# Attention stage: per-pass instruction order reworked on the Pool, Activation, Vector and Tensor engines of the embedding/attention/FFN kernel

A Trainium2 kernel in raw Bass, reviewed for correctness before it was run.

## The reference

~~~python
import numpy as np
import jax
import jax.numpy as jnp
def _softmax(x, axis=-1):
    return jax.nn.softmax(x, axis=axis)
def _gelu(x):
    return jax.nn.gelu(x, approximate=True)
def _silu(x):
    return jax.nn.silu(x)
def _sigmoid(x):
    return jax.nn.sigmoid(x)
def _layernorm(x, axis=-1, eps=1e-05):
    m = jnp.mean(x, axis=axis, keepdims=True)
    v = jnp.var(x, axis=axis, keepdims=True)
    return (x - m) / jnp.sqrt(v + eps)
def _scatter_add(tgt, idx, src, axis=0):
    return tgt.at[idx].add(src)
def _segment_sum(src, seg, n):
    return jax.ops.segment_sum(src, seg, n)
kernel_name = 'mk_early_fusion_embed_d1_tok_img768_r4_804004'
def setup_inputs(seed: int=0):
    np.random.seed(seed)
    _w = jnp.asarray
    def _rec_inputs():
        import jax
        import jax.numpy as jnp
        _rk = jax.random.key(seed)
        x = -0.00016672 + 0.999947 * jax.random.normal(jax.random.fold_in(_rk, 1), (64, 3, 64, 64), jnp.float32)
        x_txt = jax.random.randint(jax.random.fold_in(_rk, 51), (64, 77), 0, 30522, jnp.int32)
        mask_BS_i1_0 = jnp.where(jnp.ones((64, 77), dtype=bool), 1, 0).astype(jnp.int32)
        pos_BS = jnp.broadcast_to(jnp.arange(77, dtype=jnp.int32), (64, 77))
        mask_BS_i0_1 = jnp.where(jnp.ones((64, 77), dtype=bool), 0, 1).astype(jnp.int32)
        itok_BS_0_3 = jax.random.randint(jax.random.fold_in(_rk, 74), (64, 77), 0, 4, jnp.int32)
        itok_BS_0_9 = jax.random.randint(jax.random.fold_in(_rk, 75), (64, 77), 0, 10, jnp.int32)
        return (x, x_txt, mask_BS_i1_0, pos_BS, mask_BS_i0_1, itok_BS_0_3, itok_BS_0_9)
    x, x_txt, mask_BS_i1_0, pos_BS, mask_BS_i0_1, itok_BS_0_3, itok_BS_0_9 = _rec_inputs()
    def _L0_tok_setup():
        import jax, jax.numpy as jnp
        import numpy as np
        PATCH = 16
        EMB = 192
        key = jax.random.key(seed)
        k1, k2, k3 = jax.random.split(key, 3)
        x = jax.random.normal(k1, (64, 3, 96, 96), dtype=jnp.float32)
        in_dim = 3 * PATCH * PATCH
        W = jax.random.uniform(k2, (EMB, in_dim), dtype=jnp.float32, minval=-1.0, maxval=1.0) / np.sqrt(in_dim)
        b = jax.random.uniform(k3, (EMB,), dtype=jnp.float32, minval=-1.0, maxval=1.0) / np.sqrt(in_dim)
        return {'x': x, 'W': W, 'b': b}
    _L0_tok_all = _L0_tok_setup()
    _L0_tok_in = {k: v for k, v in _L0_tok_all.items() if k in ('W', 'b')}
    del _L0_tok_all
    def _L0_txt_setup():
        import jax, jax.numpy as jnp
        import numpy as np
        B, S, H = (64, 128, 192)
        VOCAB, MAX_POS, SF_LEVEL, N_ETYPES = (30522, 128, 4, 10)
        EPS = 1e-12
        def _layer_norm(x, gamma, beta):
            mu = jnp.mean(x, axis=-1, keepdims=True)
            var = jnp.mean(jnp.square(x - mu), axis=-1, keepdims=True)
            return (x - mu) * jax.lax.rsqrt(var + EPS) * gamma + beta
        key = jax.random.key(seed)
        ks = jax.random.split(key, 24)
        inp = {'input_ids': jax.random.randint(ks[0], (B, S), 0, VOCAB), 'token_type_ids': jax.random.randint(ks[1], (B, S), 0, 2), 'position_ids': jnp.broadcast_to(jnp.arange(S, dtype=jnp.int64 if jax.config.jax_enable_x64 else jnp.int32), (B, S)), 'match_entity': jax.random.randint(ks[2], (B, S), 0, 2), 'sf_entity': jax.random.randint(ks[3], (B, S), 0, SF_LEVEL), 'match_token': jax.random.randint(ks[4], (B, S), 0, 2), 'sf_token': jax.random.randint(ks[5], (B, S), 0, SF_LEVEL), 'etype_ids': jax.random.randint(ks[6], (B, S), 0, N_ETYPES), 'atype_ent_match': jax.random.randint(ks[7], (B, S), 0, 2), 'amatch_type': jax.random.randint(ks[8], (B, S), 0, 4), 'W_word': jax.random.normal(ks[9], (VOCAB, H), jnp.float32) * 0.02, 'W_type': jax.random.normal(ks[10], (2, H), jnp.float32) * 0.02, 'W_pos': jax.random.normal(ks[11], (MAX_POS, H), jnp.float32) * 0.02, 'W_match_ent': jax.random.normal(ks[12], (2, H), jnp.float32) * 0.02, 'W_sf_ent': jax.random.normal(ks[13], (SF_LEVEL, H), jnp.float32) * 0.02, 'W_match_tok': jax.random.normal(ks[14], (2, H), jnp.float32) * 0.02, 'W_sf_tok': jax.random.normal(ks[15], (SF_LEVEL, H), jnp.float32) * 0.02, 'W_etype': jax.random.normal(ks[16], (N_ETYPES, H), jnp.float32) * 0.02, 'W_atype_ent': jax.random.normal(ks[17], (2, H), jnp.float32) * 0.02, 'W_amatch': jax.random.normal(ks[18], (4, H), jnp.float32) * 0.02, 'ln_gamma': jnp.ones((H,), jnp.float32), 'ln_beta': jnp.zeros((H,), jnp.float32)}
        return inp
    _L0_txt_all = _L0_txt_setup()
    _L0_txt_in = {k: v for k, v in _L0_txt_all.items() if k in ('W_word', 'W_type', 'W_pos', 'W_match_ent', 'W_sf_ent', 'W_match_tok', 'W_sf_tok', 'W_etype', 'W_atype_ent', 'W_amatch', 'ln_gamma', 'ln_beta')}
    del _L0_txt_all
    def _L0_attn_setup():
        import jax, jax.numpy as jnp
        import numpy as np
        B, N, D = (4, 2048, 192)
        H, DH = (12, 64)
        INNER = H * DH
        key = jax.random.key(seed)
        k0, k1, k2 = jax.random.split(key, 3)
        return {'x': jax.random.normal(k0, (B, N, D), dtype=jnp.float32), 'w_qkv': jax.random.normal(k1, (D, INNER), dtype=jnp.float32) * 0.02, 'temp': jnp.ones((H, 1), dtype=jnp.float32), 'w_out': jax.random.normal(k2, (INNER, D), dtype=jnp.float32) * 0.02, 'b_out': jnp.zeros((D,), dtype=jnp.float32)}
    _L0_attn_all = _L0_attn_setup()
    _L0_attn_in = {k: v for k, v in _L0_attn_all.items() if k in ('w_qkv', 'temp', 'w_out', 'b_out')}
    del _L0_attn_all
    def _L0_ffn_setup():
        import jax, jax.numpy as jnp
        import numpy as np
        B, T, D = (2, 512, 192)
        S, R, M, K = (8, 16, 64, 4)
        H, G = (32, 64)
        def _ssinf3(x, P, C, W1, b1, W2, b2, G1, g1b, G2, g2b):
            shp = x.shape
            xf = x.reshape(-1, shp[-1])
            z = jnp.einsum('nd,sdr->nsr', xf, P)
            scores = jnp.einsum('nsr,smr->nsm', z, C)
            topv, topi = jax.lax.top_k(scores, K)
            w = jax.nn.softmax(topv, axis=-1)
            sidx = jnp.arange(S)[None, :, None]
            W1g = W1[sidx, topi]
            b1g = b1[sidx, topi]
            W2g = W2[sidx, topi]
            b2g = b2[sidx, topi]
            h = jax.nn.gelu(jnp.einsum('nsr,nskrh->nskh', z, W1g) + b1g)
            yl = jnp.einsum('nskh,nskhr->nskr', h, W2g) + b2g
            comb = jnp.einsum('nskr,nsk->nsr', yl, w)
            comb = comb.reshape(xf.shape[0], S * R)
            out = jax.nn.gelu(comb @ G1 + g1b) @ G2 + g2b
            return out.reshape(shp)
        key = jax.random.key(seed)
        k = jax.random.split(key, 8)
        rn = lambda kk, shape, s: jax.random.normal(kk, shape, dtype=jnp.float32) * s
        return {'x': rn(k[0], (B, T, D), 1.0), 'P': rn(k[1], (S, D, R), D ** (-0.5)), 'C': rn(k[2], (S, M, R), R ** (-0.5)), 'W1': rn(k[3], (S, M, R, H), R ** (-0.5)), 'b1': jnp.zeros((S, M, H), jnp.float32), 'W2': rn(k[4], (S, M, H, R), H ** (-0.5)), 'b2': jnp.zeros((S, M, R), jnp.float32), 'G1': rn(k[5], (S * R, G), (S * R) ** (-0.5)), 'g1b': jnp.zeros((G,), jnp.float32), 'G2': rn(k[6], (G, D), G ** (-0.5)), 'g2b': jnp.zeros((D,), jnp.float32)}
    _L0_ffn_all = _L0_ffn_setup()
    _L0_ffn_in = {k: v for k, v in _L0_ffn_all.items() if k in ('P', 'C', 'W1', 'b1', 'W2', 'b2', 'G1', 'g1b', 'G2', 'g2b')}
    del _L0_ffn_all
    return {'x': x, 'x_txt': x_txt, 'mask_BS_i1_0': mask_BS_i1_0, 'pos_BS': pos_BS, 'mask_BS_i0_1': mask_BS_i0_1, 'itok_BS_0_3': itok_BS_0_3, 'itok_BS_0_9': itok_BS_0_9, 'L0_tok_W': _L0_tok_in['W'], 'L0_tok_b': _L0_tok_in['b'], 'L0_txt_W_word': _L0_txt_in['W_word'], 'L0_txt_W_type': _L0_txt_in['W_type'], 'L0_txt_W_pos': _L0_txt_in['W_pos'], 'L0_txt_W_match_ent': _L0_txt_in['W_match_ent'], 'L0_txt_W_sf_ent': _L0_txt_in['W_sf_ent'], 'L0_txt_W_match_tok': _L0_txt_in['W_match_tok'], 'L0_txt_W_sf_tok': _L0_txt_in['W_sf_tok'], 'L0_txt_W_etype': _L0_txt_in['W_etype'], 'L0_txt_W_atype_ent': _L0_txt_in['W_atype_ent'], 'L0_txt_W_amatch': _L0_txt_in['W_amatch'], 'L0_txt_ln_gamma': _L0_txt_in['ln_gamma'], 'L0_txt_ln_beta': _L0_txt_in['ln_beta'], 'L0_attn_w_qkv': _L0_attn_in['w_qkv'], 'L0_attn_temp': _L0_attn_in['temp'], 'L0_attn_w_out': _L0_attn_in['w_out'], 'L0_attn_b_out': _L0_attn_in['b_out'], 'L0_ffn_P': _L0_ffn_in['P'], 'L0_ffn_C': _L0_ffn_in['C'], 'L0_ffn_W1': _L0_ffn_in['W1'], 'L0_ffn_b1': _L0_ffn_in['b1'], 'L0_ffn_W2': _L0_ffn_in['W2'], 'L0_ffn_b2': _L0_ffn_in['b2'], 'L0_ffn_G1': _L0_ffn_in['G1'], 'L0_ffn_g1b': _L0_ffn_in['g1b'], 'L0_ffn_G2': _L0_ffn_in['G2'], 'L0_ffn_g2b': _L0_ffn_in['g2b']}
def reference(x, x_txt, mask_BS_i1_0, pos_BS, mask_BS_i0_1, itok_BS_0_3, itok_BS_0_9, L0_tok_W, L0_tok_b, L0_txt_W_word, L0_txt_W_type, L0_txt_W_pos, L0_txt_W_match_ent, L0_txt_W_sf_ent, L0_txt_W_match_tok, L0_txt_W_sf_tok, L0_txt_W_etype, L0_txt_W_atype_ent, L0_txt_W_amatch, L0_txt_ln_gamma, L0_txt_ln_beta, L0_attn_w_qkv, L0_attn_temp, L0_attn_w_out, L0_attn_b_out, L0_ffn_P, L0_ffn_C, L0_ffn_W1, L0_ffn_b1, L0_ffn_W2, L0_ffn_b2, L0_ffn_G1, L0_ffn_g1b, L0_ffn_G2, L0_ffn_g2b):
    import jax
    import jax.numpy as jnp
    def _L0_tok_ref(x, W, b):
        import jax, jax.numpy as jnp
        import numpy as np
        PATCH = 16
        EMB = 192
        B, C, H, Wd = x.shape
        p = PATCH
        nH, nW = (H // p, Wd // p)
        x = x.reshape(B, C, nH, p, nW, p).transpose(0, 1, 3, 5, 2, 4)
        x = x.reshape(B, C * p * p, nH * nW).transpose(0, 2, 1)
        return jnp.einsum('bnd,ed->bne', x, W) + b
    def _L0_txt_ref(input_ids, token_type_ids, position_ids, match_entity, sf_entity, match_token, sf_token, etype_ids, atype_ent_match, amatch_type, W_word, W_type, W_pos, W_match_ent, W_sf_ent, W_match_tok, W_sf_tok, W_etype, W_atype_ent, W_amatch, ln_gamma, ln_beta):
        import jax, jax.numpy as jnp
        import numpy as np
        B, S, H = (64, 128, 192)
        VOCAB, MAX_POS, SF_LEVEL, N_ETYPES = (30522, 128, 4, 10)
        EPS = 1e-12
        def _layer_norm(x, gamma, beta):
            mu = jnp.mean(x, axis=-1, keepdims=True)
            var = jnp.mean(jnp.square(x - mu), axis=-1, keepdims=True)
            return (x - mu) * jax.lax.rsqrt(var + EPS) * gamma + beta
        emb = W_word[input_ids] + W_pos[position_ids] + W_type[(token_type_ids > 0).astype(jnp.int32)] + W_match_tok[match_token] + W_match_ent[match_entity] + W_sf_tok[sf_token] + W_sf_ent[sf_entity] + W_etype[etype_ids] + W_atype_ent[atype_ent_match]
        return _layer_norm(emb, ln_gamma, ln_beta)
    def _L0_attn_ref(x, w_qkv, temp, w_out, b_out):
        import jax, jax.numpy as jnp
        import numpy as np
        B, N, D = (4, 2048, 192)
        H, DH = (12, 64)
        INNER = H * DH
        b, n, _ = x.shape
        h = temp.shape[0]
        w = (x @ w_qkv).reshape(b, n, h, -1).transpose(0, 2, 1, 3)
        norm = jnp.sqrt(jnp.sum(w * w, axis=2, keepdims=True))
        w_normed = w / jnp.maximum(norm, 1e-12)
        logits = jnp.sum(w_normed * w_normed, axis=-1) * temp
        Pi = jax.nn.softmax(logits, axis=-1)
        Pi_norm = Pi / (jnp.sum(Pi, axis=-1, keepdims=True) + 1e-08)
        dots = jnp.einsum('bhn,bhnd->bhd', Pi_norm, w * w)[:, :, None, :]
        attn = 1.0 / (1.0 + dots)
        out = -(w * Pi[..., None]) * attn
        out = out.transpose(0, 2, 1, 3).reshape(b, n, -1)
        return out @ w_out + b_out
    def _L0_ffn_ref(x, P, C, W1, b1, W2, b2, G1, g1b, G2, g2b):
        import jax, jax.numpy as jnp
        import numpy as np
        B, T, D = (2, 512, 192)
        S, R, M, K = (8, 16, 64, 4)
        H, G = (32, 64)
        def _ssinf3(x, P, C, W1, b1, W2, b2, G1, g1b, G2, g2b):
            shp = x.shape
            xf = x.reshape(-1, shp[-1])
            z = jnp.einsum('nd,sdr->nsr', xf, P)
            scores = jnp.einsum('nsr,smr->nsm', z, C)
            topv, topi = jax.lax.top_k(scores, K)
            w = jax.nn.softmax(topv, axis=-1)
            sidx = jnp.arange(S)[None, :, None]
            W1g = W1[sidx, topi]
            b1g = b1[sidx, topi]
            W2g = W2[sidx, topi]
            b2g = b2[sidx, topi]
            h = jax.nn.gelu(jnp.einsum('nsr,nskrh->nskh', z, W1g) + b1g)
            yl = jnp.einsum('nskh,nskhr->nskr', h, W2g) + b2g
            comb = jnp.einsum('nskr,nsk->nsr', yl, w)
            comb = comb.reshape(xf.shape[0], S * R)
            out = jax.nn.gelu(comb @ G1 + g1b) @ G2 + g2b
            return out.reshape(shp)
        return _ssinf3(x, P, C, W1, b1, W2, b2, G1, g1b, G2, g2b)
    h = _L0_tok_ref(x, L0_tok_W, L0_tok_b)
    h = jnp.concatenate([h, _L0_txt_ref(x_txt, mask_BS_i1_0, pos_BS, mask_BS_i0_1, itok_BS_0_3, mask_BS_i1_0, itok_BS_0_3, itok_BS_0_9, mask_BS_i1_0, itok_BS_0_3, L0_txt_W_word, L0_txt_W_type, L0_txt_W_pos, L0_txt_W_match_ent, L0_txt_W_sf_ent, L0_txt_W_match_tok, L0_txt_W_sf_tok, L0_txt_W_etype, L0_txt_W_atype_ent, L0_txt_W_amatch, L0_txt_ln_gamma, L0_txt_ln_beta)], axis=1)
    h = h + _L0_attn_ref(_layernorm(h, axis=-1), L0_attn_w_qkv, L0_attn_temp, L0_attn_w_out, L0_attn_b_out)
    h = h + _L0_ffn_ref(_layernorm(h, axis=-1), L0_ffn_P, L0_ffn_C, L0_ffn_W1, L0_ffn_b1, L0_ffn_W2, L0_ffn_b2, L0_ffn_G1, L0_ffn_g1b, L0_ffn_G2, L0_ffn_g2b)
    return h
_drawn_inputs = setup_inputs
def setup_inputs(seed=0):
    import zlib
    import numpy as np
    out = dict(_drawn_inputs(seed))
    spreads = {'L0_txt_ln_gamma': (1.0, 0.2),
     'L0_txt_ln_beta': (0.0, 0.1),
     'L0_attn_temp': (1.0, 0.6),
     'L0_attn_b_out': (0.0, 0.1),
     'L0_ffn_b1': (0.0, 0.424),
     'L0_ffn_b2': (0.0, 0.279),
     'L0_ffn_g1b': (0.0, 0.1),
     'L0_ffn_g2b': (0.0, 0.1)}
    factors = {'L0_tok_b': 3.851, 'L0_attn_w_qkv': 8.0, 'L0_attn_w_out': 8.0}
    for name, (base, spread) in spreads.items():
        noise = np.random.default_rng([zlib.crc32(name.encode()), seed]).standard_normal(out[name].shape)
        drawn = base * np.exp(spread * noise) if base else spread * noise
        out[name] = jnp.asarray(drawn.astype(out[name].dtype))
    for name, factor in factors.items():
        out[name] = (out[name] * factor).astype(out[name].dtype)
    return out
~~~

## The kernel before

This version passed the check below.

Parts that the change does not touch are left out, as marked.

~~~python
from contextlib import ExitStack
import numpy as np
import concourse.bass as bass
from concourse import mybir
from concourse.alu_op_type import AluOpType as ALU
ACT = mybir.ActivationFunctionType
AX = mybir.AxisListType
F32 = mybir.dt.float32
BF16 = mybir.dt.bfloat16
I32 = mybir.dt.int32
B = 64
NI, NT = 16, 77
N = NI + NT
TOK = B * N
D = 192
D1 = D - 128
KIN = 768
KC = KIN // 128
JJ = 11
TT = 112
SMALL = 26
HEADS, DH = 12, 64
INNER = HEADS * DH
CH = INNER // 128
UB = 4
UT = UB * N
ST = 124
SUB = UT // ST
UNITS = B // UB
S, R, M, H, G = 8, 16, 64, 32, 64
E = S * M
TN = 496
TILES = TOK // TN
TSUB = TN // ST
EB, KH = M // 16, H // 8
PAIRS = S // 2
BLOCKS = 2 * EB
QUADS = BLOCKS * PAIRS
ZP = [0, 0, 0, 1, 1, 2]
WP = [0, 1, 2, 0, 1, 0]
ZROWS = 6 * R + 3
SENTINEL = -3.0e38
ARENA = 38000
CHOSEN = 3.0e38
EPS_TXT, EPS_LN = 1e-12, 1e-5
# ... lines 46 to 50 left out
def build(nc, t):
    with ExitStack() as ctx:
        def sem(name):
            return ctx.enter_context(nc.semaphore(name))
        def sb(name, shape, dt=F32):
            return ctx.enter_context(nc.sbuf_tensor(name, shape, dt))
        h0 = nc.dram_tensor("h0_scratch", (TOK, D), F32, kind="Internal").ap()
        h1d = nc.dram_tensor("h1_scratch", (TOK, D), F32, kind="Internal").ap()
        zq = nc.dram_tensor("z_parts", (3, S * R, TOK), BF16, kind="Internal").ap()
        bq = nc.dram_tensor("bias_codes", (S * R, TOK), F32, kind="Internal").ap()
        gq = nc.dram_tensor("gate_parts", (3, E, TOK), BF16, kind="Internal").ap()
# ... lines 62 to 70 left out
        class Carver:
            def __init__(self):
                self.at = 0
            def __call__(self, rows, shape, dt=F32):
                words = int(np.prod(shape)) * (2 if dt == BF16 else 4)
                words = -(-words // 4)
                ap = arena[0:rows, self.at:self.at + words]
# ... lines 78 to 86 left out
        banks = [ctx.enter_context(nc.psum_tensor(f"bank{i}", [128, 512], F32)) for i in range(2)]
        pair0 = ctx.enter_context(nc.psum_tensor("pair0", [128, 2, 512], F32))
        pair1 = ctx.enter_context(nc.psum_tensor("pair1", [128, 2, 512], F32))
        banks += [ctx.enter_context(nc.psum_tensor(f"bank{i}", [128, 512], F32)) for i in range(6, 8)]
# ... lines 91 to 137 left out
        mh2 = c2(ST, [SUB])
        x0 = c2(ST, [SUB, D])
        xr = c2(ST, [SUB, D])
        xb = c2(ST, [SUB, D])
        st = {k: c2(ST, [SUB, 6]) for k in "AG"}
        mv = {k: c2(ST, [SUB, 2]) for k in "AG"}
# ... lines 144 to 161 left out
        pi = c2(128, [N + 1])
        pss = c2(128, [1])
        pse = c2(128, [1])
        rsc = c2(128, [CH, UB])
        dots = c2(128, [CH, UB])
        dsc = c2(128, [CH, UB])
        dmi = c2(128, [CH, UB])
        natt = c2(128, [CH, UB])
        h1 = c2(ST, [SUB, D])
        zf = c2(128, [UT])
        zr = c2(128, [UT])
# ... lines 173 to 214 left out
        s_c2d = sem("attention_constants_dve")
        s_x0, s_xr, s_xb = sem("x0_loaded"), sem("residual_loaded"), sem("residual_biased")
        s_st = {k: sem(f"stats_{k}") for k in "AG"}
        s_mv = {k: sem(f"moments_{k}") for k in "AG"}
# ... lines 219 to 225 left out
        s_nm, s_inv, s_L = sem("norms_floored"), sem("norms_inverted"), sem("head_weights")
        s_lg, s_lt, s_lm, s_pe = sem("logits"), sem("logits_tempered"), sem("logits_max"), sem("logits_exp")
        s_pr, s_pi, s_ps, s_pse, s_pix = (sem("pi_recip"), sem("pi_made"), sem("pi_sum"), sem("pi_sum_eps"),
                                          sem("pi_complete"))
        s_pb = sem("pi_spread")
        s_wpi, s_rsc = sem("w_pi"), sem("pi_scale_copied")
        s_w2pi = sem("w2_pi")
        s_dt, s_ds, s_dm, s_na = sem("dots_summed"), sem("dots_scaled"), sem("dots_negated"), sem("neg_attn")
        s_o, s_hp, s_h1, s_h1d = sem("attended"), sem("out_product"), sem("h1_ready"), sem("h1_stored")
        s_z, s_zf, s_z1, s_zr, s_z2, s_z3, s_zd = (sem("z_product"), sem("z_copied"), sem("z_part1"), sem("z_rest"),
                                                   sem("z_part2"), sem("z_part3"), sem("z_stored"))
        s_sp, s_sc, s_v8, s_v4, s_mr = (sem("scores"), sem("scores_copied"), sem("top8"), sem("top4"),
# ... lines 238 to 250 left out
        def wait_apart(eng, *waits):
            held = [(sm, v if isinstance(v, int) else eng.to_reg(v)) for sm, v in waits]
            if any(not isinstance(v, int) for _, v in held):
                eng.wait_ge(s_const, 1)
            for sm, v in held:
                wait(eng, sm, v)
        gate_banks, code_bank, out_bank = banks[0:2], banks[3], banks[2]
        def gt_bank(s):
            return (banks[0], banks[1], pair1[:, 1])[s]
        def chunk(s, block, k):
            return (s * EB + block) * KH + k
# ... lines 262 to 284 left out
        def stage2_over(eng):
            wait(eng, s_h1d, 16 * UNITS)
            wait(eng, s_zd, 48 * UNITS)
            wait(eng, s_gd, 48 * UNITS)
# ... lines 289 to 291 left out
        def _(sp):
# ... lines 293 to 339 left out
            def load_x0(u):
                wait_apart(sp, (s_xn["A"], u))
                sp.dma_start(x0, h0_u[u]).then_inc(s_x0, 16)
            def load_xr(u):
                wait_apart(sp, (s_xb, u))
                sp.dma_start(xr, h0_u[u]).then_inc(s_xr, 16)
            def store_h1(u):
                wait_apart(sp, (s_h1, u + 1))
                sp.dma_start(h1_u[u], h1).then_inc(s_h1d, 16)
            def store_codes(u):
                wait_apart(sp, (s_z3, u + 1))
# ... lines 351 to 379 left out
            stage2_over(sp)
            def load_codes(tile, half):
                for i in range(6):
                    sp.dma_start(zst[R * i:R * i + R, half],
                                 zq_r[ZP[i], half, :, :, bass.ds(tile * TN, TN)]).then_inc(s_zl[half], 16)
            def load_gates(tile, q):
                for p in range(3):
# ... lines 387 to 435 left out
        def _(pool):
# ... lines 437 to 455 left out
            def gather(jj, par):
# ... lines 457 to 459 left out
                for bb in range(4):
                    p_.indirect_dma_start(
                        word[:, par, bb], None, t["w_word"],
                        bass.IndirectOffsetOnAxis(ap=wnow[:, par, bb:bb + 1], axis=0)).then_inc(s_word[par], 16)
            def text_rows(jj, par):
# ... lines 465 to 473 left out
                p_.tensor_tensor(tout[:, par], tmul, tbet.unsqueeze(1).to_broadcast([TT, 4, D]),
                                 ALU.add).then_inc(s_to, 1)
            def use_count(jj, par):
                if isinstance(jj, int):
# ... lines 478 to 541 left out
            pool.wait_ge(s_c2, 7)
            def rstd(k, u, eps):
                wait_apart(pool, (s_mv[k], u + 1), (s_xn[k], u))
                p_.tensor_scalar_add(ve[k], mv[k][:, :, 1], eps).then_inc(s_ve[k], 1)
# ... lines 546 to 553 left out
            def shift(u, s):
                wait(pool, s_v8, SUB * u + s + 1)
                wait(pool, s_se, SUB * u)
                p_.tensor_tensor(sd[:, s].rearrange("p (a b) -> p a b", a=S), sc[:, s, :, 0:M],
                                 v8[:, s, :, 0:1].to_broadcast([ST, S, M]), ALU.subtract).then_inc(s_sd, 1)
            def gates(u, s):
                wait(pool, s_gr, SUB * u + s + 1)
                wait(pool, s_gt, SUB * u)
                p_.tensor_tensor(gg[:, s].rearrange("p (a b) -> p a b", a=S),
                                 gu[:, s].rearrange("p (a b) -> p a b", a=S),
                                 gr[:, s].unsqueeze(2).to_broadcast([ST, S, M]), ALU.mult).then_inc(s_gg, 1)
            def gate_part3(u, s):
                wait(pool, s_g2, SUB * u + s + 1)
                p_.tensor_tensor(gh[:, 2, :, ST * s:ST * s + ST], grr[:, s],
                                 gh[:, 1, :, ST * s:ST * s + ST], ALU.subtract).then_inc(s_g3, 1)
            def w2_pi(u):
                for c in range(CH):
                    wait(pool, s_wpi, CH * u + c + 1)
                    p_.tensor_tensor(w2pi[:, c], wpi[:, c], wv[:, c], ALU.mult).then_inc(s_w2pi, 1)
            def attended(u, c):
                if c == 0:
                    wait(pool, s_na, u + 1)
                    wait(pool, s_w2pi, CH * (u + 1))
                o = wpi[:, c].rearrange("p (b n) -> p b n", b=UB)
                p_.tensor_tensor(o, o, natt[:, c].unsqueeze(2).to_broadcast([128, UB, N]), ALU.mult).then_inc(s_o, 1)
            def residual_biased(u):
                wait(pool, s_xr, 16 * (u + 1))
                wait(pool, s_h1, u)
                p_.tensor_tensor(xb, xr, bout.unsqueeze(1).to_broadcast([ST, SUB, D]), ALU.add).then_inc(s_xb, 1)
            def pass_pool(i):
                a, b, g = i, i - 1, i - 2
                if has(g):
                    rstd("G", g, EPS_LN)
                if has(b):
                    w2_pi(b)
                if has(g):
                    z_rest(g)
                for c in range(CH):
                    if has(b):
                        attended(b, c)
                    if has(g):
                        if c == 0:
                            shift(g, 0)
                        if c == 3:
                            shift(g, 1)
                if has(g):
                    z_part3(g)
                    gates(g, 0)
                    shift(g, 2)
                if has(b):
                    residual_biased(b)
                if has(g):
                    gates(g, 1)
                    gate_part3(g, 0)
                if has(a + 1):
                    rstd("A", a + 1, EPS_LN)
                if has(g):
                    gates(g, 2)
                    gate_part3(g, 1)
                    gate_part3(g, 2)
            pool.wait_ge(s_w2l, 16 * (6 + UB + S))
            rstd("A", 0, EPS_LN)
            for i in range(4):
                pass_pool(i)
            with pool.Fori(4, UNITS - 1) as i:
                pass_pool(i)
            for i in range(UNITS - 1, UNITS + 2):
                pass_pool(i)
            stage2_over(pool)
            p_.memset(zst[96:ZROWS], 1.0).then_inc(s_ones, 1)
            pool.wait_ge(s_ones, 1)
            p_.memset(y1[G:G + 1], 1.0).then_inc(s_ones, 1)
            with pool.Fori(0, TILES) as tile:
                wait_apart(pool, (s_comb, tile + 1), (s_bl, 16 * (tile + 1)))
                p_.tensor_tensor(code, comb, bias_t, ALU.add).then_inc(s_cb, 1)
        @block.scalar
        def _(act):
            a_ = nc.scalar
            for k in range(8):
                wait(act, s_ips, k + 1)
                wait(act, s_idma[k % 2], 16 * (k // 2))
                a_.copy(img[:, k % 2], banks[k % 2][:, 0:D]).then_inc(s_iev, 1)
                wait(act, s_iev, k + 1)
                act.dma_start(h0_b[8 * k:8 * k + 8, 0:NI, :], img[:, k % 2]).then_inc(s_idma[k % 2], 16)
            stage1_over(act)
            def xT(k, u):
                wait(act, s_tp[k], u + 1)
                a_.copy(xt0[k], banks[0][:, 0:UT])
                a_.copy(xt1[k], banks[1][0:D1, 0:UT]).then_inc(s_xt_[k], 1)
            def w_copy(u, c):
                wait(act, s_wp, CH * u + c + 1)
                wait(act, s_w2pi, CH * (u - 1) + c + 1)
# ... lines 646 to 657 left out
                wait(act, s_zd, 48 * u)
                wait(act, s_z3, u)
                a_.copy(zf, pair1[:, 1, 0:UT]).then_inc(s_zf, 1)
                a_.copy(zh[:, 0], pair1[:, 1, 0:UT]).then_inc(s_z1, 1)
            def z_part2(u):
                wait(act, s_zr, u + 1)
                a_.copy(zh[:, 1], zr).then_inc(s_z2, 1)
            def scores_copy(u, s):
                wait(act, s_sp, SUB * u + s + 1)
                wait(act, s_mr, SUB * u)
                wait(act, s_sd, SUB * u)
                a_.copy(sc[:, s, :, 0:M], banks[2][0:ST, :].rearrange("p (a b) -> p a b", a=S)).then_inc(s_sc, 1)
            def logits_exp(u):
                wait(act, s_lm, u + 1)
                a_.activation(pe_, lg, ACT.Exp, bias=nmax, accum_out=psm).then_inc(s_pe, 1)
            def scores_exp(u, s):
                wait(act, s_sd, SUB * u + s + 1)
                wait(act, s_gu, SUB * u)
                a_.activation(se[:, s], sd[:, s], ACT.Exp).then_inc(s_se, 1)
            def gate_part1(u, s):
                wait(act, s_gt, SUB * u + s + 1)
                if s == 0:
                    wait(act, s_gd, 48 * u)
                    wait(act, s_bp, u)
                a_.copy(gh[:, 0, :, ST * s:ST * s + ST],
                        gt_bank(s)[:, 0:4 * ST].rearrange("p (a b) -> p a b", a=4)).then_inc(s_g1, 1)
            def gate_part2(u, s):
                wait(act, s_grr, SUB * u + s + 1)
                a_.copy(gh[:, 1, :, ST * s:ST * s + ST], grr[:, s]).then_inc(s_g2, 1)
            def pass_act(i):
                a, g = i, i - 2
                if has(g - 1):
                    copy_bias(g - 1)
                if has(a):
                    xT("A", a)
                if has(g):
                    xT("G", g)
                if has(g):
                    z_copies(g)
                for c in range(CH):
                    if has(a):
                        w_copy(a, c)
                    if has(g):
                        if c < SUB:
                            scores_copy(g, c)
                        if c == 1:
                            z_part2(g)
                        if c == 3:
                            scores_exp(g, 0)
                if has(g):
                    scores_exp(g, 1)
                    scores_exp(g, 2)
                    gate_part1(g, 0)
                    gate_part2(g, 0)
                if has(a):
                    logits_exp(a)
                if has(g):
                    for s in range(1, SUB):
                        gate_part1(g, s)
                        gate_part2(g, s)
            for i in range(4):
                pass_act(i)
            with act.Fori(4, UNITS) as i:
                pass_act(i)
            for i in range(UNITS, UNITS + 2):
                pass_act(i)
# ... lines 724 to 755 left out
        def _(dve):
# ... lines 757 to 759 left out
            dve.wait_ge(s_tl, 16 * 7)
            v_.tensor_scalar(small_ids[0:2], small_ids[0:2], 0, None, ALU.is_gt).then_inc(s_cstd, 1)
            dve.wait_ge(s_cstd, 2)
            def onehots(jj, par):
                wait(dve, s_tps, jj - 1)
                v_.tensor_scalar(ohp[:, par].rearrange("p a b -> p (a b)"), pos_ids[:, bass.ds(jj * 448, 448)],
                                 iota_f, None, ALU.is_equal)
                v_.tensor_scalar(ohs[:, par].rearrange("p a b -> p (a b)"), small_ids[:, bass.ds(jj * 448, 448)],
                                 rowidx, None, ALU.is_equal).then_inc(s_oh, 1)
            def words(jj, par, base=0):
                wait(dve, s_tps, jj + 1)
                if isinstance(jj, int):
                    uses = jj // 2 + 1
                    wait(dve, s_word[par], 64 * uses + (16 if par == 0 else 0))
                else:
                    wait(dve, s_word[par], 32 * (jj - par) + 64 + (16 if par == 0 else 0))
                v_.tensor_tensor(emb[:, par].rearrange("p (a b) -> p a b", a=2),
                                 (pair0, pair1)[par][0:TT, :, 0:2 * D],
                                 word[:, par].rearrange("p (a b) d -> p a (b d)", a=2), ALU.add).then_inc(s_emb, 1)
                wait(dve, s_emb, jj + 1)
                for bb in range(4):
                    last = v_.bn_stats(tst[:, bb], emb[:, par, D * bb:D * bb + D])
                last.then_inc(s_tst, 1)
                wait_apart(dve, (s_tst, jj + 1))
                for bb in range(4):
                    last = v_.bn_aggr(tmv[:, bb], tst[:, bb])
                last.then_inc(s_tmv, 1)
            def normed(jj, par):
# ... lines 788 to 816 left out
            dve.wait_ge(s_w2l, 16 * (6 + UB + S))
            def bn_stats(k, u, src):
                for s in range(SUB):
                    last = v_.bn_stats(st[k][:, s], src[:, s])
                last.then_inc(s_st[k], 1)
            def bn_aggr(k, u):
                wait_apart(dve, (s_st[k], u + 1))
                for s in range(SUB):
                    last = v_.bn_aggr(mv[k][:, s], st[k][:, s])
                last.then_inc(s_mv[k], 1)
            def norm(k, u, src, s):
                if s == 0:
                    wait(dve, s_rs[k], u + 1)
# ... lines 830 to 833 left out
                    one.then_inc(s_xn[k], 1)
            def top(u, s):
                n = SUB * u + s
                wait_apart(dve, (s_sc, n + 1), (s_sd, n - s))
                for g in range(S):
                    last = v_.max(v8[:, s, g], sc[:, s, g, 0:M])
                last.then_inc(s_v8, 1)
                wait(dve, s_v8, n + 1)
                v_.tensor_copy(v4[:, s, :, 0:4], v8[:, s, :, 0:4]).then_inc(s_v4, 1)
                wait_apart(dve, (s_v4, n + 1))
                for g in range(S):
                    last = v_.match_replace(mr[:, s, g], v4[:, s, g], sc[:, s, g], CHOSEN)
                last.then_inc(s_mr, 1)
            def raw(u, s):
                n = SUB * u + s
                wait(dve, s_se, n + 1)
                wait(dve, s_mr, n + 1)
                wait(dve, s_gg, SUB * u)
                v_.scalar_tensor_tensor(out=gu[:, s].rearrange("p (a b) -> p a b", a=S), in0=mr[:, s, :, 0:M],
                                        scalar=CHOSEN, in1=se[:, s].rearrange("p (a b) -> p a b", a=S),
                                        op0=ALU.is_equal, op1=ALU.mult).then_inc(s_gu, 1)
                wait(dve, s_gu, n + 1)
                v_.tensor_reduce(gs[:, s], gu[:, s].rearrange("p (a b) -> p a b", a=S), AX.X, ALU.add).then_inc(s_gs, 1)
                wait(dve, s_gs, n + 1)
                v_.reciprocal(gr[:, s], gs[:, s]).then_inc(s_gr, 1)
            def rest(u, s):
                n = SUB * u + s
                wait(dve, s_g1, n + 1)
                wait(dve, s_g3, SUB * u)
                v_.tensor_tensor(grr[:, s], gt_bank(s)[:, 0:4 * ST].rearrange("p (a b) -> p a b", a=4),
                                 gh[:, 0, :, ST * s:ST * s + ST], ALU.subtract).then_inc(s_grr, 1)
            def start_pass(i):
                a, u, g = i, i - 1, i - 2
                if has(u):
                    wait(dve, s_pe, u + 1)
                    v_.reciprocal(prc, psm).then_inc(s_pr, 1)
                if has(g):
                    wait(dve, s_h1, g + 1)
                    bn_stats("G", g, h1)
                if has(u):
                    wait(dve, s_pr, u + 1)
                    v_.tensor_scalar(pi[:, 0:N], pe_, prc, None, ALU.mult).then_inc(s_pi, 1)
                if has(g):
                    bn_aggr("G", g)
                if has(a):
                    norm("A", a, x0, 0)
                if has(u):
                    wait(dve, s_pi, u + 1)
                    v_.tensor_reduce(pss, pi[:, 0:N], AX.X, ALU.add).then_inc(s_ps, 1)
                if has(a):
                    norm("A", a, x0, 1)
                if has(u):
                    wait(dve, s_ps, u + 1)
                    v_.tensor_scalar(pse, pss, 1e-8, None, ALU.add).then_inc(s_pse, 1)
                if has(a):
                    norm("A", a, x0, 2)
                if has(u):
                    wait(dve, s_pse, u + 1)
                    v_.reciprocal(pi[:, N:N + 1], pse).then_inc(s_pix, 1)
            def w_pi(u, c):
                wait(dve, s_pb, CH * u + c + 1)
                pb = pair0[:, c % 2, 0:UB * (N + 1)].rearrange("p (b n) -> p b n", b=UB)
                v_.tensor_tensor(wpi[:, c].rearrange("p (b n) -> p b n", b=UB),
                                 wv[:, c].rearrange("p (b n) -> p b n", b=UB), pb[:, :, 0:N],
                                 ALU.mult).then_inc(s_wpi, 1)
                v_.tensor_copy(rsc[:, c], pb[:, :, N]).then_inc(s_rsc, 1)
            def attn_dots(u, c):
                wait(dve, s_w2pi, CH * u + c + 1)
                v_.tensor_reduce(dots[:, c], w2pi[:, c].rearrange("p (b n) -> p b n", b=UB), AX.X,
                                 ALU.add).then_inc(s_dt, 1)
            def neg_attn(u):
                wait(dve, s_dt, CH * (u + 1))
                wait(dve, s_rsc, CH * (u + 1))
                v_.tensor_tensor(dsc, dots, rsc, ALU.mult).then_inc(s_ds, 1)
                wait(dve, s_ds, u + 1)
                v_.tensor_scalar(dmi, dsc, -1.0, -1.0, ALU.mult, ALU.add).then_inc(s_dm, 1)
                wait(dve, s_dm, u + 1)
                v_.reciprocal(natt, dmi).then_inc(s_na, 1)
            def head_weights(u):
                wait(dve, s_wsq, CH * (u + 1))
                v_.tensor_scalar(n2m, n2, 1e-24, None, ALU.max).then_inc(s_nm, 1)
                wait(dve, s_nm, u + 1)
                v_.reciprocal(inv, n2m).then_inc(s_inv, 1)
                wait(dve, s_inv, u + 1)
                for b in range(UB):
                    last = v_.tensor_tensor(lsel[:, b, :, 0:HEADS], maskh,
                                            inv[:, :, b:b + 1].to_broadcast([128, CH, HEADS]), ALU.mult)
                last.then_inc(s_L, 1)
            def logits_max(u):
                wait(dve, s_lg, u + 1)
                v_.tensor_scalar(lg, pair1[:, 0, 0:N], tempc, None, ALU.mult).then_inc(s_lt, 1)
                wait(dve, s_lt, u + 1)
                v_.tensor_reduce(nmax, lg, AX.X, ALU.max, negate=True).then_inc(s_lm, 1)
            def residual(u):
                wait(dve, s_hp, u + 1)
                wait(dve, s_xb, u + 1)
                wait(dve, s_h1d, 16 * u)
                v_.tensor_tensor(h1[:, 0:2], banks[3][0:ST, 0:2 * D].rearrange("p (a b) -> p a b", a=2),
                                 xb[:, 0:2], ALU.add)
                v_.tensor_tensor(h1[:, 2], banks[2][0:ST, 0:D], xb[:, 2], ALU.add).then_inc(s_h1, 1)
            def stats_a(u):
                wait(dve, s_x0, 16 * (u + 1))
                bn_stats("A", u, x0)
                bn_aggr("A", u)
            def pass_dve(i):
                a, b, g = i, i - 1, i - 2
                start_pass(i)
                if has(b):
                    w_pi(b, 0)
                    w_pi(b, 1)
                if has(g):
                    for s in range(SUB):
                        norm("G", g, h1, s)
                if has(b):
                    w_pi(b, 2)
                    w_pi(b, 3)
                    attn_dots(b, 0)
                    attn_dots(b, 1)
                    w_pi(b, 4)
                    w_pi(b, 5)
                    for c in range(2, CH):
                        attn_dots(b, c)
                    neg_attn(b)
                if has(g):
                    top(g, 0)
                    top(g, 1)
                    raw(g, 0)
                    top(g, 2)
                    raw(g, 1)
                if has(a):
                    head_weights(a)
                if has(g):
                    raw(g, 2)
                    rest(g, 0)
                if has(a + 1):
                    stats_a(a + 1)
                if has(a):
                    logits_max(a)
                if has(g):
                    rest(g, 1)
                    rest(g, 2)
                if has(b):
                    residual(b)
            stats_a(0)
            for i in range(4):
                pass_dve(i)
            with dve.Fori(4, UNITS - 1) as i:
                pass_dve(i)
            for i in range(UNITS - 1, UNITS + 2):
                pass_dve(i)
            stage2_over(dve)
            def gate_quad(tile, quad):
                wait(dve, s_hid, 2 * QUADS * tile + 2 * quad + 2)
                wait(dve, s_gb, QUADS * tile + quad + 1)
                block, j = divmod(quad, PAIRS)
                if j == 0:
                    wait(dve, s_code, QUADS * tile + PAIRS * (block - 1))
                v_.tensor_tensor(gated[:, block % 2, j], hid[:, quad % 4],
                                 gate_banks[quad % 2][:, 0:TN].unsqueeze(1).to_broadcast([128, KH, TN]),
                                 ALU.mult).then_inc(s_gat, 1)
            def add_out(tile, half, par):
                wait(dve, s_f2, 2 * tile + half + 1)
                if half == 0:
                    wait(dve, s_h1l, 16 * (tile + 1))
                    if isinstance(tile, int):
                        wait(dve, s_od[par], 16 * (tile // 2 + 1))
                    else:
                        wait(dve, s_od[par], 8 * (tile - par) + 16)
                v_.tensor_tensor(outt[:, par, 2 * half:2 * half + 2],
                                 out_bank[0:ST, 0:2 * D].rearrange("p (a b) -> p a b", a=2),
                                 h1t[:, 2 * half:2 * half + 2], ALU.add).then_inc(s_out, 1)
            def tile_dve(tile, par, first):
                for quad in range(QUADS):
                    gate_quad(tile, quad)
                    if not first:
                        for half in range(2):
                            if quad == OUT2_AT[half] + 1:
                                add_out(tile - 1, half, 1 - par)
            tile_dve(0, 0, True)
            with dve.Fori(0, (TILES - 2) // 2) as i:
# ... lines 1014 to 1019 left out
        def _(pe):
# ... lines 1021 to 1023 left out
            for k in range(8):
                wait(pe, s_iev, k - 1)
                for c in range(KC):
                    t_.matmul(banks[k % 2][:, 0:D], xt[:, c, 128 * k:128 * k + 128], wtok[:, c],
                              start=(c == 0), stop=False)
                t_.matmul(banks[k % 2][:, 0:D], ones_row, tokb, start=False, stop=True).then_inc(s_ips, 1)
            pe.wait_ge(s_tl, 16 * 7)
            def tables(jj, par):
# ... lines 1032 to 1047 left out
            def transposes(k, u, other_done):
                wait(pe, s_xn[k], u + 1)
                wait(pe, *other_done)
                for s in range(SUB):
                    t_.transpose(banks[0][:, ST * s:ST * s + ST], xn[k][:, s, 0:128], ident[0:ST, 0:ST])
                    last = t_.transpose(banks[1][0:D1, ST * s:ST * s + ST], xn[k][:, s, 128:D],
                                        ident[0:ST, 0:ST])
                last.then_inc(s_tp[k], 1)
            def w_product(u, c):
                if c == 0:
                    wait(pe, s_xt_["A"], u + 1)
                if c < 2:
                    wait(pe, s_rsc, CH * (u - 1) + 5 + c)
                else:
                    wait(pe, s_wsq, CH * u + c - 1)
                o = pair0[:, c % 2, 0:UT]
                t_.matmul(o, wq0[:, 128 * c:128 * c + 128], xt0["A"], start=True, stop=False)
                t_.matmul(o, wq1[:, 128 * c:128 * c + 128], xt1["A"], start=False, stop=True).then_inc(s_wp, 1)
            def bias(u):
                wait(pe, s_g3, SUB * (u + 1))
                wait(pe, s_lt, u + 3 if has(u + 2) else UNITS)
                for i in range(6):
                    for j in range(PAIRS):
                        mm = t_.matmul(pair1[32 * j:32 * j + 32, 0, 0:UT], b2p[:, j, WP[i]], gh[:, ZP[i], j],
                                       start=(i == 0), stop=(i == 5), skip_group_check=True)
                mm.then_inc(s_bp, 1)
            def z_product(u):
                wait(pe, s_xt_["G"], u + 1)
                wait(pe, s_grr, SUB * u)
                t_.matmul(pair1[:, 1, 0:UT], pz0, xt0["G"], start=True, stop=False)
                t_.matmul(pair1[:, 1, 0:UT], pz1, xt1["G"], start=False, stop=True).then_inc(s_z, 1)
            def scores(u, s):
                if s == 0:
                    wait(pe, s_zf, u + 1)
                    wait(pe, s_h1, u + 1)
                wait(pe, s_sc, SUB * u + s)
                t_.matmul(banks[2][0:ST, :], zf[:, ST * s:ST * s + ST], cbd, start=True, stop=True).then_inc(s_sp, 1)
            def logits(u):
                wait(pe, s_L, u + 1)
# ... lines 1087 to 1091 left out
                last.then_inc(s_lg, 1)
            def spread_pi(u, c):
                wait(pe, s_pix, u + 1)
                if c < 2:
                    wait(pe, s_wsq, CH * u + 5 + c)
                else:
                    wait(pe, s_rsc, CH * u + c - 1)
                for b in range(UB):
                    last = t_.matmul(pair0[:, c % 2, (N + 1) * b:(N + 1) * (b + 1)], headsel[:, b, c],
                                     pi, start=True, stop=True)
                last.then_inc(s_pb, 1)
            def gates_transposed(u, s):
                wait(pe, s_z1, u + 1)
                wait(pe, s_gg, SUB * u + s + 1)
                for q in range(4):
                    last = t_.transpose(gt_bank(s)[:, ST * q:ST * q + ST], gg[:, s, 128 * q:128 * q + 128],
                                        ident[0:ST, 0:ST])
                last.then_inc(s_gt, 1)
            def out_product(u, s):
                if s == 0:
                    wait(pe, s_o, CH * (u + 1))
                    wait(pe, s_h1, u)
                if s == 2:
                    wait(pe, s_sc, SUB * u)
                o = banks[3][0:ST, D * s:D * s + D] if s < 2 else banks[2][0:ST, 0:D]
                for c in range(CH):
                    last = t_.matmul(o, wpi[:, c, ST * s:ST * s + ST], wout[:, c], start=(c == 0), stop=(c == CH - 1))
                if s == 2:
                    last.then_inc(s_hp, 1)
            def pass_pe(i):
                a, b, g = i, i - 1, i - 2
                gates_read = (s_grr, SUB * (g - 1) + 2)
                if has(g - 1):
                    bias(g - 1)
                if has(a):
                    transposes("A", a, gates_read)
                if has(b):
                    for c in range(4):
                        spread_pi(b, c)
                if has(g):
                    transposes("G", g, (s_xt_["A"], a + 1) if has(a) else gates_read)
                if has(b):
                    spread_pi(b, 4)
                    spread_pi(b, 5)
                if has(g):
                    z_product(g)
                for c in range(CH):
                    if has(a):
                        w_product(a, c)
                    if has(g) and c < SUB:
                        scores(g, c)
                if has(b):
                    out_product(b, 0)
                if has(g):
                    gates_transposed(g, 0)
                if has(b):
                    out_product(b, 1)
                if has(a):
                    logits(a)
                if has(g):
                    gates_transposed(g, 1)
                if has(b):
                    out_product(b, 2)
                if has(g):
                    gates_transposed(g, 2)
            for i in range(4):
                pass_pe(i)
            with pe.Fori(4, UNITS) as i:
                pass_pe(i)
            for i in range(UNITS, UNITS + 2):
                pass_pe(i)
            bias(UNITS - 1)
            stage2_over(pe)
            pe.wait_ge(s_ones, 2)
            pe.wait_ge(s_w, 64)
            def hidden(tile, pair):
                block, j = divmod(pair // 2, PAIRS)
# ... lines 1169 to 1196 left out
            def out1(tile):
                wait(pe, s_cb, tile + 1)
                wait(pe, s_h1l, 16 * (tile + 1))
                t_.matmul(out_bank[0:G, 0:TN], g1w[:], code, start=True, stop=True).then_inc(s_f1, 1)
            def out2(tile, half):
                wait(pe, s_y1, tile + 1)
                if half == 1:
                    wait(pe, s_out, 2 * tile + 1)
                for k in range(2):
                    x = ST * (2 * half + k)
                    mm = t_.matmul(out_bank[0:ST, D * k:D * k + D], y1[:, x:x + ST], g2w[:],
                                   start=True, stop=True)
                mm.then_inc(s_f2, 1)
            def tile_pe(tile, first, last):
                for quad in range(QUADS):
# ... lines 1212 to 1227 left out
                    if not first:
                        if quad == OUT1_AT:
                            out1(tile - 1)
                        for half in range(2):
                            if quad == OUT2_AT[half]:
                                out2(tile - 1, half)
            spread(0, 0)
            for pair in range(3):
# ... lines 1236 to 1245 left out
def kernel(**inputs):
# ... lines 1247 to 1287 left out
    for name, v in arrays.items():
        v = np.ascontiguousarray(v)
        feed["in_" + name] = v
        t[name] = nc.dram_tensor("in_" + name, v.shape, mybir.dt.from_np(v.dtype), kind="ExternalInput").ap()
    t["out"] = nc.dram_tensor("out_h", (B, N, D), F32, kind="ExternalOutput").ap()
# ... lines 1293 to 1296 left out
~~~

## The change

The attention stage is software-pipelined over 16 units, with units a=i, b=i-1 and g=i-2 in flight in pass i. The change takes the softmax finish (`prc`, `pi`, `pss`, `pse`) and the "G" layer-norm statistics from the head of the next Vector pass and puts them at the tail of the current one, interleaved with the two halves of the residual so that dependent small ops do not stall each other. `rstd("G", ...)` moves to the end of the Pool pass to match. The Tensor engine then starts a pass with the first two `spread_pi` calls, and `transposes("A", ...)` and `xT("A", ...)` go ahead of the FFN bias work. The arithmetic is meant to be unchanged.

~~~diff
--- before.py
+++ after.py
@@ -581,10 +581,8 @@
                 wait(pool, s_h1, u)
                 p_.tensor_tensor(xb, xr, bout.unsqueeze(1).to_broadcast([ST, SUB, D]), ALU.add).then_inc(s_xb, 1)
             def pass_pool(i):
                 a, b, g = i, i - 1, i - 2
-                if has(g):
-                    rstd("G", g, EPS_LN)
                 if has(b):
                     w2_pi(b)
                 if has(g):
                     z_rest(g)
@@ -603,15 +601,17 @@
                 if has(b):
                     residual_biased(b)
                 if has(g):
                     gates(g, 1)
+                    gates(g, 2)
                     gate_part3(g, 0)
                 if has(a + 1):
                     rstd("A", a + 1, EPS_LN)
                 if has(g):
-                    gates(g, 2)
                     gate_part3(g, 1)
                     gate_part3(g, 2)
+                if has(b):
+                    rstd("G", b, EPS_LN)
             pool.wait_ge(s_w2l, 16 * (6 + UB + S))
             rstd("A", 0, EPS_LN)
             for i in range(4):
                 pass_pool(i)
@@ -685,12 +685,12 @@
                 wait(act, s_grr, SUB * u + s + 1)
                 a_.copy(gh[:, 1, :, ST * s:ST * s + ST], grr[:, s]).then_inc(s_g2, 1)
             def pass_act(i):
                 a, g = i, i - 2
+                if has(a):
+                    xT("A", a)
                 if has(g - 1):
                     copy_bias(g - 1)
-                if has(a):
-                    xT("A", a)
                 if has(g):
                     xT("G", g)
                 if has(g):
                     z_copies(g)
@@ -861,36 +861,32 @@
                 wait(dve, s_g1, n + 1)
                 wait(dve, s_g3, SUB * u)
                 v_.tensor_tensor(grr[:, s], gt_bank(s)[:, 0:4 * ST].rearrange("p (a b) -> p a b", a=4),
                                  gh[:, 0, :, ST * s:ST * s + ST], ALU.subtract).then_inc(s_grr, 1)
-            def start_pass(i):
-                a, u, g = i, i - 1, i - 2
-                if has(u):
-                    wait(dve, s_pe, u + 1)
+            def end_pass(a, b):
+                if has(a):
+                    wait(dve, s_pe, a + 1)
                     v_.reciprocal(prc, psm).then_inc(s_pr, 1)
-                if has(g):
-                    wait(dve, s_h1, g + 1)
-                    bn_stats("G", g, h1)
-                if has(u):
-                    wait(dve, s_pr, u + 1)
+                if has(b):
+                    residual(b, 0)
+                if has(a):
+                    wait(dve, s_pr, a + 1)
                     v_.tensor_scalar(pi[:, 0:N], pe_, prc, None, ALU.mult).then_inc(s_pi, 1)
-                if has(g):
-                    bn_aggr("G", g)
+                if has(b):
+                    residual(b, 1)
                 if has(a):
-                    norm("A", a, x0, 0)
-                if has(u):
-                    wait(dve, s_pi, u + 1)
+                    wait(dve, s_pi, a + 1)
                     v_.tensor_reduce(pss, pi[:, 0:N], AX.X, ALU.add).then_inc(s_ps, 1)
+                    wait(dve, s_ps, a + 1)
+                    v_.tensor_scalar(pse, pss, 1e-8, None, ALU.add).then_inc(s_pse, 1)
+                if has(b):
+                    wait(dve, s_h1, b + 1)
+                    bn_stats("G", b, h1)
                 if has(a):
-                    norm("A", a, x0, 1)
-                if has(u):
-                    wait(dve, s_ps, u + 1)
-                    v_.tensor_scalar(pse, pss, 1e-8, None, ALU.add).then_inc(s_pse, 1)
-                if has(a):
-                    norm("A", a, x0, 2)
-                if has(u):
-                    wait(dve, s_pse, u + 1)
+                    wait(dve, s_pse, a + 1)
                     v_.reciprocal(pi[:, N:N + 1], pse).then_inc(s_pix, 1)
+                if has(b):
+                    bn_aggr("G", b)
             def w_pi(u, c):
                 wait(dve, s_pb, CH * u + c + 1)
                 pb = pair0[:, c % 2, 0:UB * (N + 1)].rearrange("p (b n) -> p b n", b=UB)
                 v_.tensor_tensor(wpi[:, c].rearrange("p (b n) -> p b n", b=UB),
@@ -923,22 +919,26 @@
                 wait(dve, s_lg, u + 1)
                 v_.tensor_scalar(lg, pair1[:, 0, 0:N], tempc, None, ALU.mult).then_inc(s_lt, 1)
                 wait(dve, s_lt, u + 1)
                 v_.tensor_reduce(nmax, lg, AX.X, ALU.max, negate=True).then_inc(s_lm, 1)
-            def residual(u):
-                wait(dve, s_hp, u + 1)
-                wait(dve, s_xb, u + 1)
-                wait(dve, s_h1d, 16 * u)
-                v_.tensor_tensor(h1[:, 0:2], banks[3][0:ST, 0:2 * D].rearrange("p (a b) -> p a b", a=2),
-                                 xb[:, 0:2], ALU.add)
-                v_.tensor_tensor(h1[:, 2], banks[2][0:ST, 0:D], xb[:, 2], ALU.add).then_inc(s_h1, 1)
+            def residual(u, half):
+                if half == 0:
+                    wait(dve, s_hp, u + 1)
+                    wait(dve, s_xb, u + 1)
+                    wait(dve, s_h1d, 16 * u)
+                    v_.tensor_tensor(h1[:, 0:2], banks[3][0:ST, 0:2 * D].rearrange("p (a b) -> p a b", a=2),
+                                     xb[:, 0:2], ALU.add)
+                else:
+                    v_.tensor_tensor(h1[:, 2], banks[2][0:ST, 0:D], xb[:, 2], ALU.add).then_inc(s_h1, 1)
             def stats_a(u):
                 wait(dve, s_x0, 16 * (u + 1))
                 bn_stats("A", u, x0)
                 bn_aggr("A", u)
             def pass_dve(i):
                 a, b, g = i, i - 1, i - 2
-                start_pass(i)
+                if has(a):
+                    for s in range(SUB):
+                        norm("A", a, x0, s)
                 if has(b):
                     w_pi(b, 0)
                     w_pi(b, 1)
                 if has(g):
@@ -970,11 +970,11 @@
                 if has(a):
                     logits_max(a)
                 if has(g):
                     rest(g, 1)
+                end_pass(a, b)
+                if has(g):
                     rest(g, 2)
-                if has(b):
-                    residual(b)
             stats_a(0)
             for i in range(4):
                 pass_dve(i)
             with dve.Fori(4, UNITS - 1) as i:
@@ -1120,22 +1120,24 @@
                     last.then_inc(s_hp, 1)
             def pass_pe(i):
                 a, b, g = i, i - 1, i - 2
                 gates_read = (s_grr, SUB * (g - 1) + 2)
+                if has(b):
+                    spread_pi(b, 0)
+                    spread_pi(b, 1)
+                if has(a):
+                    transposes("A", a, gates_read)
                 if has(g - 1):
                     bias(g - 1)
-                if has(a):
-                    transposes("A", a, gates_read)
-                if has(b):
-                    for c in range(4):
-                        spread_pi(b, c)
+                if has(b):
+                    spread_pi(b, 2)
+                    spread_pi(b, 3)
                 if has(g):
                     transposes("G", g, (s_xt_["A"], a + 1) if has(a) else gates_read)
+                    z_product(g)
                 if has(b):
                     spread_pi(b, 4)
                     spread_pi(b, 5)
-                if has(g):
-                    z_product(g)
                 for c in range(CH):
                     if has(a):
                         w_product(a, c)
                     if has(g) and c < SUB:
~~~

## The check

The check is the build for the chip, then a run in the instruction-level simulator with its race detector on. The run must end, and the outputs must be finite and agree with the reference within bounds. The ways it can end:

A. it passes
B. a data race: two accesses to the same memory (SBUF, PSUM or DRAM) that nothing orders, a PSUM bank conflict among them
C. a semaphore race: a wait that different increments can meet, or an increment or clear that is not ordered with a wait and can change what the wait sees
D. deadlock or hang: instructions wait on each other for ever, whether the build finds the cycle, the simulator stops, or the run times out
E. NaN or inf turns up in an output or on the way
F. wrong values: finite, but they differ from the reference by more than the check allows
G. a read of memory that was never written or still holds another tile's data, or an access out of bounds
H. the build refuses the kernel: no space, an operand or instruction that the hardware rules do not allow, or a check of the builder such as low-precision accumulation
I. the chip stops the program with an error

## The review, before the run

Only the order changes, so the risks are a cycle of waits, an ordering that used to be implied by position, and unit numbering at the loop ends.

**Unit coverage.** `rstd("G", b)` runs in passes 1 to 16, giving units 0 to 15. `end_pass(a, b)` makes `pi` in passes 0 to 15 and the residual with "G" statistics in passes 1 to 16. `norm("G", g)` runs in passes 2 to 17, one pass after its statistics. Counts on `s_pix`, `s_h1`, `s_mv["G"]` and `s_xn["G"]` stay at one per unit.

**Cycle through `end_pass`.**
- `s_pe >= a+1` needs `logits_exp(a)`. On Activation that follows `gate_part2(g, 0)`, which needs only `rest(g, 0)`, already issued.
- `s_hp >= b+1` needs `out_product(b, 2)`, which sits before `gates_transposed(g, 2)`. The tensor work ahead of it needs `s_gg` up to 3g+2, hence `raw(g, 1)`, already issued.
- `s_xb >= b+1` needs `residual_biased(b)`, ahead of `gates(g, 1)` on Pool.
- Nothing here needs `rest(g, 2)`.

**Pool.** `gates(g, 2)` needs `s_gr >= 3g+3`, from `raw(g, 2)`, which does not need `gate_part3(g, 0)`. At the pass end, `rstd("G", b)` needs `bn_aggr("G", b)`. The `gate_part3` calls before it need `rest(g, 2)`, which follows `end_pass`. No loop closes.

**Tensor and Activation heads.** `spread_pi(b, 0)` waits on `s_pix` from the previous pass. `transposes("A")` then feeds `xT("A")`, and `bias(g-1)` feeds `copy_bias(g-1)`, in the same order on both engines. `z_product(g)` now precedes `spread_pi(b, 4)`. It needs `xT("G", g)` and `s_grr >= 3g`, neither of which needs `w_pi(b, 4)`.

**`pi`.** The tail write for unit a could overtake the matmul reads for b. `w_pi(b, 5)` has already waited for `s_pb >= 6b+6` in that pass, so those reads are finished. `pe_`, `psm`, `lg` and `nmax` are rewritten only after `logits_max(a+1)`, later on Vector.

**`h1` and banks 2 and 3.** Only the second half of the residual raises `s_h1`. Vector runs in order, so it covers the first half. `bn_stats("G", b, h1)` waits for it, `scores` waits `s_h1 >= u+1` before reusing `banks[2]`, and `out_product` waits `s_h1 >= u` before reusing `banks[3]`. The store is covered by `wait(dve, s_h1d, 16 * u)`.

**`pair1`.** `rest(g, 2)` now comes after `s_pix` and `s_h1`, so neither implies it any longer. Its bank `pair1[:, 1]` is next written by `z_product`, which has its own `wait(pe, s_grr, SUB * u)`. In `pair1[:, 0]`, `bias` waits on `s_lt`. `logits(a)` waits on `s_L`, which depends on all `w_copy(a, ...)` calls, and these still follow `copy_bias(g-1)`.

**`banks[0]`, `banks[1]`, `pair0`.** `gates_read` is 3(g-1)+2, so both transposed gate banks are read before `transposes("A")`. "G" waits on `s_xt_["A"]`. `spread_pi` 0 and 1 wait for `s_wsq` 6b+5 and 6b+6.

**Statistics.** `mv["G"]` is rewritten after `norm("G", g)`, which waited for `s_rs["G"]`, so Pool has read it. `rs["G"]` is protected by the `s_xn["G"]` wait.

**Same-engine reads after writes.** Each new Vector dependence keeps a wait: `s_pr`, `s_pi`, `s_ps`, `s_pse`, `s_h1`, `s_st`. Shapes, dtypes, values and matmul flags are untouched.

**Least trusted place.** This is the SP queue, whose pass order is not shown. `residual(b, 0)` now runs before `rest(g, 2)` and waits for `store_h1(g)`. If SP issued the gate store of g before `store_h1(g)`, there would be a cycle. `h1` of g is ready a whole pass before those gates, so that order would be strange. `load_xr(b)` must already precede that store, because `residual_biased(b)` precedes `gates(g, 1)`.

Chances: A 86%, B 4%, C 1%, D 6%, E 0.5%, F 1%, G 0.5%, H 0.5%, I 0.5%.

Forecast: A

## The result

The version passed the check.

## Which parts matter

Each of these was run through the same check:

- the change without its part at lines 585 to 586 (from `if has(g):`) of the kernel before: failed with a data race ("RaceCondition: Single-core race (core 0) / WRITE(arena) without proper synchronization with prior op READ(arena) which is Pool instruction #168, but this WRITE is only synchronized with Pool instructions through #167. / Prior Instruction I-1482 :  PL TensorTensor wait:S[var_eps_G]>=1 out=[dt.float32@arena_set+8581:[[38000, 124], [1, 3]]] in=[dt.float32@arena_set+8575:[[38000, 124], [1, 3]], dt.float32@arena_set+6793:[[38000, 124], [1, 3]]] op=AluOpType.pow  update:S[rstd_G]++1")

## Why

The change moves instructions and keeps their operands. It holds because each moved instruction still runs once per unit and stays on the safe side of the waits it meets.

**`rstd("G", ...)`, the one part that was run.** `UNITS` is 16. The new tail call `rstd("G", b, EPS_LN)` serves units 0 to 15 in passes 1 to 16, one pass before the removed head call would have served them.

Reuse of `ve["G"]` is guarded indirectly, by `wait_apart(pool, (s_mv[k], u + 1), (s_xn[k], u))`. `norm` raises `s_xn` only after `wait(dve, s_rs[k], u + 1)`. So `s_xn >= u` shows that the previous unit's power has read `ve`.

That guard assumes one call per unit. With the head call left in, unit 0 is served at the tail of pass 1 and again at the head of pass 2. The second call asks for `s_mv >= 1` and `s_xn >= 0`, and the first call had already met both. Nothing then waits for the first power.

The run reports this: the earlier read is the `AluOpType.pow` instruction with `wait:S[var_eps_G]>=1`. The writer's operands are not printed. That it is the second call's `tensor_scalar_add` is inferred.

**Vector tail against Activation.** Vector runs `rest(g, 0)`, `logits_max(a)`, `rest(g, 1)`, `end_pass`, `rest(g, 2)`. `end_pass` waits for `s_pe`, raised by `logits_exp(a)`, which on Activation follows `gate_part2(g, 0)`. That one needs only `rest(g, 0)`. Placing `end_pass` ahead of `rest(g, 0)` would close a cycle (not run).

**Vector tail against Pool and Tensor.** `residual(b, 0)` needs `s_xb`. On Pool, `residual_biased(b)` stands ahead of `rstd("G", b)`, which waits for `bn_aggr("G", b)` after that residual. With `rstd("G", b)` ahead of `residual_biased(b)`, Pool and Vector would wait on each other (not run). `s_hp` comes from `out_product(b, 2)`, ahead of `gates_transposed(g, 2)`, so the wait on `s_hp` does not need `rest(g, 2)`, which comes last.

**`pi`.** `end_pass` now rewrites `pi` for unit a in the pass where Tensor reads it for b. `w_pi(b, 5)` stands earlier on Vector and waits for `s_pb >= 6b + 6`, which covers all six `spread_pi` calls.

**`h1` in two halves.** Only `residual(b, 1)` raises `s_h1`, and it follows `residual(b, 0)` on the same engine. `bn_stats("G", b, h1)` waits for it. An increment on the first half could have let readers in before `h1[:, 2]` was written (not run).

**PSUM.** `transposes("A")` waits for `gates_read`, which covers both gate banks it overwrites. The third, `pair1[:, 1]`, is covered by `wait(pe, s_grr, SUB * u)` in `z_product`. `z_product` now precedes `spread_pi(b, 4)`. It needs `norm("G", g)`, which on Vector has `norm("A", a)`, `w_pi(b, 0)` and `w_pi(b, 1)` ahead of it in the pass, and not `w_pi(b, 4)`.

**Not settled.** Apart from the whole version, only the head call's removal was tested. The other placements rest on reading and on the one pass. The SP order and the rest of `rstd` are among the lines left out. Nothing shown measures speed.

## On a chip

No chip run is shown, so timing on the device is open. The Trainium skill page "VectorE: DVE Perf Modes" says that the Vector engine's drain does not make a same-engine read-after-write safe; the code keeps a wait at each link of the moved chain. That the single `s_h1` increment also covers `residual(b, 0)` rests on in-order completion on Vector, which no chip run shown tests.

## The review in hindsight

The forecast was right. The step that the extra run bears on was the unit count: "`rstd("G", b)` runs in passes 1 to 16, giving units 0 to 15", with one count per unit on the four semaphores it lists. The run with the head call left in shows that the wait in `rstd` depends on this property.

There are two small gaps. Under "Statistics" the review covers `mv["G"]` and `rs["G"]` but never names `ve["G"]`, whose read by the power is the one reported in that run; the same `s_xn` wait guards it. It also says `lg` and `nmax` are "rewritten only after `logits_max(a+1)`". In fact `logits_max(a+1)` itself rewrites them, and their earlier readers are covered because `end_pass` has already waited for `s_pe`. Neither gap alters the forecast.

The remaining doubt, the SP order, concerned lines left out, and the pass shows no deadlock there.

## What to carry to other kernels

When a stage moves to another pass of a software pipeline, count that it still runs exactly once per unit and that the old call is gone. A buffer guarded through a consumer's counter, as `ve` is through `s_xn`, loses that guard when the stage runs twice for one unit: the second call's waits are already met. The shown run with the old call left in failed with a data race, so check the scratch buffers inside the moved helper as well as its output.
